# A change to a kernel

A Trainium2 kernel in Tile for eight cores. Each change is traced through the code before it is run; then its result is given, and at the end why.

## The inputs

From the reference program:

~~~python
kernel_name = 'mk_cond_resid_d1_seqx_r2_7c2c72'
_drawn_inputs = setup_float32
def setup_float32(seed: int=0):
    np.random.seed(seed)
    _w = jnp.asarray
    def _rec_inputs():
        import jax
        import jax.numpy as jnp
        _rk = jax.random.key(0)
        x = 7.22e-05 + 1 * jax.random.normal(jax.random.fold_in(_rk, 1), (32, 512, 512), jnp.float32)
        _lenS = 512 - jax.random.randint(jax.random.fold_in(_rk, 7), (32,), 0, max(1, 512 // 4) + 1, jnp.int32)
        _lenS2 = 512 - jax.random.randint(jax.random.fold_in(_rk, 8), (32,), 0, max(1, 512 // 4) + 1, jnp.int32)
        cond_512 = 0.0061147 + 1.02565 * jax.random.normal(jax.random.fold_in(_rk, 11), (32, 256), jnp.float32)
        return (x, cond_512)
    x, cond_512 = _rec_inputs()
    def _L0_cond_setup():
        import jax, jax.numpy as jnp
        import numpy as np
        import math
        HEAD_NUM = 16
        EPS = 1e-08
        def modulated_linear(x, s, aff_w, aff_b, w, b):
            style = s @ aff_w.T + aff_b
            w_mod = w[None, :, :] * style[:, None, :]
            demod = jax.lax.rsqrt(jnp.sum(w_mod * w_mod, axis=2) + EPS)
            w_mod = w_mod * demod[:, :, None]
            return jnp.einsum('bni,boi->bno', x, w_mod) + b
        key = jax.random.key(0)
        ks = jax.random.split(key, 6)
        B, N, F, S = (8, 512, 512, 256)
        return {'x': jax.random.normal(ks[0], (B, N, F), dtype=jnp.float32), 's': jax.random.normal(ks[1], (B, S), dtype=jnp.float32), 'k_aff_w': jax.random.normal(ks[2], (F, S), dtype=jnp.float32) * 0.02, 'k_aff_b': jnp.ones((F,), dtype=jnp.float32), 'k_w': jax.random.normal(ks[3], (F, F), dtype=jnp.float32) * 0.02, 'k_b': jnp.zeros((F,), dtype=jnp.float32), 'o_aff_w': jax.random.normal(ks[4], (F, S), dtype=jnp.float32) * 0.02, 'o_aff_b': jnp.ones((F,), dtype=jnp.float32), 'o_w': jax.random.normal(ks[5], (F, F), dtype=jnp.float32) * 0.02, 'o_b': jnp.zeros((F,), dtype=jnp.float32)}
    _L0_cond_all = _L0_cond_setup()
    _L0_cond_in = {k: v for k, v in _L0_cond_all.items() if k in ('k_aff_w', 'k_aff_b', 'k_w', 'k_b', 'o_aff_w', 'o_aff_b', 'o_w', 'o_b')}
    del _L0_cond_all
    return {'x': x, 'cond_512': cond_512, 'L0_cond_k_aff_w': _L0_cond_in['k_aff_w'], 'L0_cond_k_aff_b': _L0_cond_in['k_aff_b'], 'L0_cond_k_w': _L0_cond_in['k_w'], 'L0_cond_k_b': _L0_cond_in['k_b'], 'L0_cond_o_aff_w': _L0_cond_in['o_aff_w'], 'L0_cond_o_aff_b': _L0_cond_in['o_aff_b'], 'L0_cond_o_w': _L0_cond_in['o_w'], 'L0_cond_o_b': _L0_cond_in['o_b']}
def setup_float32(seed=0):
    import zlib
    import numpy as np
    out = dict(_drawn_inputs(seed))
    spreads = {'L0_cond_k_aff_b': (1.0, 0.2),
     'L0_cond_k_b': (0.0, 0.1),
     'L0_cond_o_aff_b': (1.0, 0.2),
     'L0_cond_o_b': (0.0, 0.1)}
    factors = {}
    for name, (base, spread) in spreads.items():
        noise = np.random.default_rng([zlib.crc32(name.encode()), seed]).standard_normal(out[name].shape)
        drawn = base * np.exp(spread * noise) if base else spread * noise
        out[name] = jnp.asarray(drawn.astype(out[name].dtype))
    for name, factor in factors.items():
        out[name] = (out[name] * factor).astype(out[name].dtype)
    return out
def setup_inputs():
    return {k: jnp.asarray(v).astype(jnp.bfloat16) for k, v in setup_float32(0).items()}
~~~

## The kernel

This version passes the check below.

~~~python
import numpy as np
import ml_dtypes
import concourse.tile as tile
from concourse import mybir, bass
from concourse.kernels.custom_comms.operand import get_peer_info
from concourse.libnrt import ArmIdentity
BF = mybir.dt.bfloat16
F32 = mybir.dt.float32
AL = mybir.AluOpType
AF = mybir.ActivationFunctionType
AX = mybir.AxisListType
ET = mybir.EngineType
CORES = ("core_a", "core_b", "hbm")
NCH = 4
PIECES = [[(0, 0, 512), (1, 0, 512)]] * 3 + [[(0, 0, 256), (1, 0, 256), (0, 256, 512), (1, 256, 512)]]
SCALE = 1.0 / (32.0 ** 0.5)
def input_shard_spec():
    return {"x": (CORES, None, None), "cond_512": (CORES, None)}
def _rank_pa(arm, r):
    base = arm.logical - arm.logical % 8
    for k in range(128):
        a = ArmIdentity(k, n=128)
        if a.logical == base + r:
            return a.pa
def _consts():
    c = np.zeros((128, 308), np.float32)
    c[:, 0:128] = np.eye(128)
    for k in range(128):
        for m in range(128):
            if k // 32 == m // 32:
                c[k, 128 + m] = 1.0 if k % 2 == m % 2 else 2.0 ** 80
        c[k, 256 + k % 32] = 1.0
    for k in range(128):
        c[k, 304 + (k // 32) % 2] = 1.0
    for ic in range(4):
        c[ic, 288 + ic * 4:288 + ic * 4 + 4] = 1.0
    return c.astype(ml_dtypes.bfloat16)
def kernel(tc, ins, outs):
    nc = tc.nc
    out = outs[0]
    PE, ACT, DVE, POOL, SP = nc.tensor, nc.scalar, nc.vector, nc.gpsimd, nc.sync
    x = ins["x"]
    of = out[:, :, :]
    cdram = nc.inline_tensor(_consts(), name="kconsts")
    mm = PE.matmul
    with (
        tc.sbuf_pool(name="st", bufs=1) as st,
        tc.sbuf_pool(name="db", bufs=1) as db,
        tc.psum_pool(name="ps", bufs=1) as pp,
    ):
        def bank(k):
            return pp.tile([128, 512], F32, name=f"b{k}", tag=f"b{k}")
        def bank16(k):
            return pp.tile([128, 1024], BF, name=f"h{k}", tag=f"b{k}")
        def two(k):
            return pp.tile([128, 1024], F32, name=f"w{k}", tag=f"w{k}")
        def two16(k):
            return pp.tile([128, 2048], BF, name=f"v{k}", tag=f"w{k}")
        cst = st.tile([128, 308], BF, name="cst")
        identF = st.tile([128, 128], F32, name="identF")
        cond = st.tile([4, 256], BF, name="cond")
        kb16 = st.tile([16, 4, 32], BF, name="kb16")
        abk4 = st.tile([4, 128], BF, name="abk4")
        abo4 = st.tile([4, 128], BF, name="abo4")
        obb = st.tile([128, 512], BF, name="obb")
        X = [st.tile([128, 4, 512], BF, name=f"X{i}") for i in range(2)] + [None, None]
        mk = st.tile([128, 2], F32, name="mk")
        Wk = st.tile([128, 4, 4, 512], BF, name="Wk")
        Wo = st.tile([128, 16, 512], BF, name="Wo")
        condT = st.tile([128, 2, 4], BF, name="condT")
        stk = st.tile([128, 4, 4], F32, name="stk")
        sto = st.tile([128, 4, 4], F32, name="sto")
        stk2 = st.tile([128, 4, 4], BF, name="stk2")
        lnk = st.tile([128, 16], F32, name="lnk")
        dmk = st.tile([128, 4, 4], F32, name="dmk")
        demk = st.tile([128, 16], F32, name="demk")
        kbT = st.tile([128, 16], F32, name="kbT")
        eps = st.tile([128, 1], F32, name="eps")
        V2 = st.tile([128, 16, 4, 2, 33], BF, name="V2")
        recv = {}
        for i in range(NCH):
            for k in PIECES[i]:
                recv[i, k] = st.tile([128, 7, 2, k[2] - k[1]], BF, name=f"r{i}_{k[0]}_{k[1]}")
        ident = cst[:, 0:128]
        Lm = cst[:, 128:256]
        Im = cst[:, 256:288]
        ind = cst[0:4, 288:304]
        xT, K, E, att, attT, S, T = {}, {}, {}, {}, {}, {}, {}
        order = [(i, k) for i in range(NCH) for k in PIECES[i]]
        souts = [recv[p][:] for p in order]
        def load():
            pk = T["pk"] = db.tile([128, 4096], BF, name="pk", tag="K2")
            kw = T["kw"] = pk[:, 0:2048].rearrange("p (a s) -> p a s", a=4)
            affk = T["affk"] = pk[:, 2048:3072].rearrange("p (a s) -> p a s", a=4)
            ow = T["ow"] = db.tile([128, 4, 512], BF, name="ow", tag="X2")
            ACT.dma_start(out=cst[:], in_=cdram[:, :])
            SP.dma_start(out=cond[:], in_=ins["cond_512"][:, :])
            SP.dma_start(out=affk, in_=ins["L0_cond_k_aff_w"][:, :].rearrange("(a p) s -> p a s", p=128))
            ACT.dma_start(out=abk4[:], in_=ins["L0_cond_k_aff_b"][:].rearrange("(a p) -> a p", a=4))
            SP.dma_start(out=kw, in_=ins["L0_cond_k_w"][:, :].rearrange("(a p) s -> p a s", p=128))
            loadx(0)
            ACT.dma_start(out=kb16[:], in_=ins["L0_cond_k_b"][:].rearrange("(a p) -> a p", a=16).unsqueeze(1).to_broadcast([16, 4, 32]))
            affo = T["affo"] = db.tile([128, 4, 256], BF, name="affo", tag="affo")
            SP.dma_start(out=affo[:], in_=ins["L0_cond_o_aff_w"][:, :].rearrange("(a p) s -> p a s", p=128))
            loadx(1)
            SP.dma_start(out=abo4[:], in_=ins["L0_cond_o_aff_b"][:].rearrange("(a p) -> a p", a=4))
            SP.dma_start(out=ow[:], in_=ins["L0_cond_o_w"][:, :].rearrange("(a p) s -> p a s", p=128))
            SP.dma_start(out=obb[:], in_=ins["L0_cond_o_b"][:].unsqueeze(0).to_broadcast([128, 512]))
        def loadx(i):
            if X[i] is None:
                X[i] = db.tile([128, 4, 512], BF, name=f"X{i}", tag=f"X{i}")
            SP.dma_start(out=X[i][:], in_=x[:, i * 128:(i + 1) * 128, :].rearrange("c n f -> n c f"))
        def do_xb(i):
            POOL.tensor_tensor(X[i][:], X[i][:], obb[:].unsqueeze(1).to_broadcast([128, 4, 512]), AL.add)
        def do_xT(i, ks=(4, 5)):
            xT[i] = db.tile([128, 4, 4, 128], BF, name="xT", tag="xT")
            for hf in range(2):
                b = bank16(ks[hf])
                for j in range(8):
                    ic, c = 2 * hf + j // 4, j % 4
                    PE.transpose(b[:, j * 128:(j + 1) * 128], X[i][:, c, ic * 128:(ic + 1) * 128], ident)
                dst = xT[i][:, 2 * hf:2 * hf + 2, :, :].rearrange("p a c n -> p (a c n)")
                if hf == 0:
                    ACT.copy(dst, b[:])
                else:
                    DVE.tensor_copy(dst, b[:])
        def trans_aff(a, b):
            for sc in range(2):
                for ic in range(4):
                    PE.transpose(b[:, sc * 512 + ic * 128:sc * 512 + ic * 128 + 128], a[:, ic, sc * 128:(sc + 1) * 128], ident)
        def trans_w(w, b):
            for j in range(16):
                ic, oc = j // 4, j % 4
                PE.transpose(b[:, j * 128:(j + 1) * 128], w[:, oc, ic * 128:(ic + 1) * 128], ident)
        def style(sb, ab, affT):
            mm(sb[:, 0:16], ab[:], ind, start=True, stop=False, skip_group_check=True)
            for ic in range(4):
                for sc in range(2):
                    mm(sb[:, ic * 4:ic * 4 + 4], affT[:, sc, ic * 128:(ic + 1) * 128], condT[:, sc, :], start=False, stop=(ic == 3 and sc == 1), skip_group_check=True)
        def demod(b, w2, s2, ln, dm):
            for oc in range(4):
                for ic in range(4):
                    mm(b[:, oc * 4:oc * 4 + 4], w2[:, ic, oc * 128:(oc + 1) * 128], s2[:, ic, :], start=(ic == 0), stop=(ic == 3), skip_group_check=True)
            ACT.activation(ln[:], b[:, 0:16], AF.Ln, bias=eps[:])
            ACT.activation(dm[:].rearrange("p a c -> p (a c)"), ln[:], AF.Exp, scale=-0.5)
        def shuffle(b, src, dst):
            bv = b[:, 0:16].rearrange("p (a e) -> p a e", e=4)
            for e in range(4):
                for c in range(4):
                    mm(bv[32 * c:32 * c + 32, :, e], identF[:, 32 * e:32 * e + 32], src[:, :, c], start=True, stop=True, skip_group_check=True)
            DVE.tensor_copy(dst[:], b[:, 0:16])
        def prep_k():
            affkT = T["pk"][:, 3072:4096].rearrange("p (a c) -> p a c", a=2)
            wkT = db.tile([128, 4, 512], BF, name="wkT", tag="E")
            wk2 = T["wk2"] = db.tile([128, 4, 512], BF, name="wk2", tag="att")
            b = bank16(4)
            for sc in range(2):
                PE.transpose(b[:, sc * 4:sc * 4 + 4], cond[:, sc * 128:(sc + 1) * 128], ident[0:4, 0:4])
            DVE.tensor_copy(condT[:].rearrange("p a c -> p (a c)"), b[:, 0:8])
            b = bank16(5)
            trans_aff(T["affk"], b)
            DVE.tensor_copy(T["pk"][:, 3072:4096], b[:])
            sb = bank(6)
            style(sb, abk4, affkT)
            w = two16("A")
            trans_w(T["kw"], w)
            DVE.tensor_copy(stk[:].rearrange("p a c -> p (a c)"), sb[:, 0:16])
            DVE.tensor_tensor(stk2[:], stk[:], stk[:], AL.mult)
            for hf in range(2):
                ACT.copy(wkT[:, 2 * hf:2 * hf + 2, :].rearrange("p a n -> p (a n)"), w[:, hf * 1024:(hf + 1) * 1024])
            for ic in range(4):
                for c in range(4):
                    if c == 3:
                        POOL.tensor_scalar(Wk[:, ic, c, :], wkT[:, ic, :], stk[:, ic, c:c + 1], None, op0=AL.mult)
                    else:
                        DVE.tensor_scalar(Wk[:, ic, c, :], wkT[:, ic, :], stk[:, ic, c:c + 1], None, op0=AL.mult)
            do_xT(0)
            for hf in range(2):
                ACT.activation(wk2[:, 2 * hf:2 * hf + 2, :].rearrange("p a n -> p (a n)"), w[:, hf * 1024:(hf + 1) * 1024], AF.Square)
        def prep_k2():
            b = bank(7)
            demod(b, T["wk2"], stk2, lnk, dmk)
            b = bank(6)
            mm(b[:, 0:16], kb16[:].rearrange("p a b -> p (a b)"), ident[0:16, 0:16], start=True, stop=True)
            DVE.tensor_copy(kbT[:], b[:, 0:16])
        def prep_o1():
            ow = T["ow"]
            tq = db.tile([128, 2048], BF, name="tq", tag="attT")
            affoT = tq[:, 0:1024].rearrange("p (a c) -> p a c", a=2)
            ld = T["ld"] = tq[:, 1024:2048].bitcast(F32)
            wo2 = T["wo2"] = db.tile([128, 4, 512], BF, name="wo2", tag="att")
            woT = T["woT"] = db.tile([128, 4, 512], BF, name="woT", tag="X3")
            b = bank16(4)
            trans_aff(T["affo"], b)
            DVE.tensor_copy(tq[:, 0:1024], b[:])
            for hf in range(2):
                b = bank16(5 + hf)
                for j in range(8):
                    ic, oc = 2 * hf + j // 4, j % 4
                    PE.transpose(b[:, j * 128:(j + 1) * 128], ow[:, oc, ic * 128:(ic + 1) * 128], ident)
                ACT.activation(wo2[:, 2 * hf:2 * hf + 2, :].rearrange("p a n -> p (a n)"), b[:], AF.Square)
                DVE.tensor_copy(woT[:, 2 * hf:2 * hf + 2, :].rearrange("p a n -> p (a n)"), b[:])
            sb = bank(7)
            style(sb, abo4, affoT)
            sto2 = T["sto2"] = db.tile([128, 4, 128], BF, name="sto2", tag="affo")
            DVE.tensor_copy(sto[:].rearrange("p a c -> p (a c)"), sb[:, 0:16])
            ACT.activation(sto2[:].rearrange("p a (c r) -> p (a c) r", r=32), sb[:, 0:16].unsqueeze(2).to_broadcast([128, 16, 32]), AF.Square)
            loadx(2)
        def prep_o2():
            ld, wo2, sto2 = T["ld"], T["wo2"], T["sto2"]
            b = bank(4)
            for ic in range(4):
                mm(b[:], sto2[:, ic, :], wo2[:, ic, :], start=(ic == 0), stop=(ic == 3))
            ACT.activation(ld, b[:], AF.Ln, bias=eps[:])
            ACT.activation(ld, ld, AF.Exp, scale=-0.5)
            R = T["R"] = db.tile([128, 4, 4, 4, 32], BF, name="R", tag="att")
            for ic in range(4):
                (POOL if ic % 2 else DVE).tensor_tensor(
                    R[:, ic], ident.rearrange("p (e d) -> p e d", e=4).unsqueeze(2).to_broadcast([128, 4, 4, 32]),
                    sto[:, ic, :].unsqueeze(1).unsqueeze(3).to_broadcast([128, 4, 4, 32]), AL.mult)
        def prep_o3(hs):
            ld, R, woT = T["ld"], T["R"], T["woT"]
            for h in hs:
                b = bank(4 + h % 4)
                mm(b[:], R[:, h // 4, h % 4].rearrange("p c d -> p (c d)"), woT[:, h // 4, :], start=True, stop=True)
                if h % 3 == 1:
                    ACT.copy(Wo[:, h, :], b[:])
                    POOL.tensor_tensor(Wo[:, h, :], Wo[:, h, :], ld, AL.mult)
                else:
                    DVE.tensor_tensor(Wo[:, h, :], b[:], ld, AL.mult)
        def do_kx(i, g, k, mid=None):
            if g == 0:
                K[i] = db.tile([128, 16, 4, 16, 2], BF, name="K", tag="K")
            b = bank(k)
            for hh in range(4):
                h = 4 * g + hh
                for ic in range(4):
                    for c in range(4):
                        mm(b[32 * c:32 * c + 32, hh * 128:hh * 128 + 128], Wk[:, ic, c, h * 32:h * 32 + 32], xT[i][:, ic, c, :], start=(ic == 0), stop=(ic == 3), skip_group_check=True)
            T["kxb", g] = b
        def kx_evac(i, g):
            b = T["kxb", g]
            for hh in range(4):
                h = 4 * g + hh
                ACT.activation(K[i][:, :, :, h, :].rearrange("p e q t -> p t q e"), b[:, hh * 128:hh * 128 + 128].rearrange("p (t q e) -> p t q e", q=4, t=2), AF.Identity, bias=kbT[:, h:h + 1], scale=demk[:, h:h + 1])
        def do_K2(i, hf):
            if hf == 0:
                T["K2"] = db.tile([128, 64, 2, 32], BF, name="K2", tag="K2")
            for x_ in range(2):
                DVE.tensor_scalar(T["K2"][:, hf * 32:hf * 32 + 32, x_, :], K[i][:, hf * 8:hf * 8 + 8].rearrange("p a q h t -> p (a q) (h t)"), mk[:, x_:x_ + 1], None, op0=AL.mult)
        def do_V(i):
            for hf in range(2):
                b = bank16(6 + hf)
                for j in range(8):
                    PE.transpose(b[:, j * 128:(j + 1) * 128], K[i][:, hf * 8 + j].rearrange("p q h t -> p (q h t)"), ident)
                for x_ in range(2):
                    ACT.activation(V2[:, hf * 8:hf * 8 + 8, :, x_, 0:32], b[:].rearrange("p (a c d) -> p a c d", a=8, c=4), AF.Copy, scale=mk[:, x_:x_ + 1])
        def do_S(i, cp):
            b = S[i, cp] = two("AB"[cp])
            for p in range(16):
                for q in range(4):
                    m = p * 4 + q
                    mm(b[32 * q:32 * q + 32, p * 64:p * 64 + 64], K[i][64 * cp:64 * cp + 64, p, q].rearrange("p h t -> p (h t)"),
                       T["K2"][64 * cp:64 * cp + 64, m].rearrange("p x (h t) -> p x t h", t=2), start=(p % 8 == 0), stop=False, skip_group_check=True)
            mx = db.tile([128, 32, 2], F32, name="mx", tag="mx", bufs=2)
            DVE.tensor_reduce(mx[:], b[:].rearrange("p (a t j) -> p a t j", a=32, t=2), AX.X, AL.max, negate=True)
            nm = db.tile([128, 32, 2], BF, name="nm", tag="nm", bufs=2)
            DVE.tensor_scalar(nm[:], mx[:], -1e-20, None, op0=AL.min)
            D = S[i, cp, "D"] = db.tile([128, 32, 16, 2], BF, name="D", tag="D", bufs=2)
            DVE.tensor_tensor(D[:], nm[:].unsqueeze(2).to_broadcast([128, 32, 16, 2]),
                              Im.rearrange("p (h t) -> p h t", t=2).unsqueeze(1).to_broadcast([128, 32, 16, 2]), AL.mult)
        def do_D(i, c):
            cp, f = c // 2, c % 2
            b = S[i, cp][:, f * 512:f * 512 + 512]
            D = S[i, cp, "D"][:, f * 16:f * 16 + 16, :, :]
            mm(b, Lm, D.rearrange("p a h t -> p a t h"), start=False, stop=True, skip_group_check=True)
            if c == 0:
                E[i] = db.tile([128, 2, 16, 2, 32], BF, name="E", tag="E")
            ACT.activation(E[i][:, cp, f * 8:f * 8 + 8].rearrange("p a x m -> p (a x m)"), b, AF.Exp, scale=SCALE)
        def do_AV(i, u):
            hf, qp = u // 2, u % 2
            if u == 0:
                att[i] = db.tile([128, 4, 2, 2, 2, 32, 2], BF, name="att", tag="att")
                attT[i] = db.tile([128, 16, 2, 64], BF, name="attT", tag="attT")
            b = two("AB"[u % 2])
            bv = b[:].rearrange("p (f y) -> p f y", f=2)[:, :, 0:264].rearrange("p f (x e d) -> p f x e d", x=2, d=33)
            for f in range(2):
                for e in range(4):
                    p = hf * 8 + f * 4 + e
                    for c in range(4):
                        mm(bv[32 * c:32 * c + 32, f, :, e, :], E[i][64 * qp:64 * qp + 64, c // 2, p, c % 2, :], V2[64 * qp:64 * qp + 64, p, c, :, :], start=True, stop=True, skip_group_check=True)
            bz = bv.rearrange("p f x e d -> p f (x e) d")
            rz = db.tile([128, 2, 8], F32, name="rz", tag="rz", bufs=2)
            DVE.reciprocal(rz[:], bz[:, :, :, 32])
            for f in range(2):
                DVE.tensor_tensor(att[i][:, u, :, f].rearrange("p x a d b -> p x a b d"),
                                  bz[:, f, :, 0:32].rearrange("p (x a b) d -> p x a b d", b=2, x=2),
                                  rz[:, f, :].rearrange("p (x a b) -> p x a b", b=2, x=2).unsqueeze(4).to_broadcast([128, 2, 2, 2, 32]), AL.mult)
            dst = attT[i][:].rearrange("p h t m -> p (h t m)").bitcast(F32).rearrange("p (h t qp x hf k) -> p hf qp x k t h", h=16, t=2, qp=2, x=2, hf=2)[:, hf, qp]
            DVE.transpose(dst, att[i][:, u].rearrange("p x f a d b -> p (x f a d b)").bitcast(F32))
        def O_part(i, hs, bs, o0, o1):
            for h in hs:
                for c in range(4):
                    lhs = attT[i][32 * c:32 * c + 32, h].rearrange("p t m -> p (t m)")
                    mm(bs[c][:, 0:o1 - o0], lhs, Wo[32 * c:32 * c + 32, h, o0:o1], start=(h == 0), stop=(h == 15))
        def Y(i, c0, c1, o0, o1):
            if i < NCH - 1:
                return X[i][:, c0:c1, o0:o1]
            if "Y" not in T:
                T["Y"] = db.tile([128, 2, 4, 256], BF, name="Y", tag="K")
            return T["Y"][:, o0 // 256, c0:c1, :]
        def O_evac(i, bs, o0, o1, cs):
            for c in cs:
                DVE.tensor_tensor(Y(i, c, c + 1, o0, o1)[:, 0], bs[c][:, 0:o1 - o0], X[i][:, c, o0:o1], AL.add)
        def send(cc, i, ks):
            for arm in tc.SwitchCoreId([ET.Pool, ET.SP], n=128):
                me = arm.logical % 8
                for k in ks:
                    src = Y(i, 2 * k[0], 2 * k[0] + 2, k[1], k[2])
                    sm = cc.sems[order.index((i, k))]
                    if me:
                        info = get_peer_info(arm.pa, _rank_pa(arm, 0))
                        cc.remote_dma(recv[i, k][:, me - 1], src, remote_sem=sm, pid=info.peer_pid,
                                      routing_id=info.peer_routing_id, dma_engine_mask=info.peer_dma_mask,
                                      local_sem=cc.sems[len(order)])
                        if (i, k) == order[-1]:
                            n = bin(info.peer_dma_mask).count("1")
                            cc.wait_inc(cc.sems[len(order)], n * len(order), acquire_for_writing=[X[j][:] for j in range(NCH - 1)] + [T["Y"][:]], block_collective=True)
                    else:
                        if (i, k) == order[0]:
                            cc.wait_entry_barrier(synchronizes=[recv[order[0]][:]])
                        dst = of[:, i * 128:(i + 1) * 128, k[1]:k[2]].rearrange("(r c) n f -> n r c f", c=4)
                        SP.dma_start(out=dst[:, 0, 2 * k[0]:2 * k[0] + 2, :], in_=src)
                        tot = sum(bin(get_peer_info(_rank_pa(arm, r), arm.pa).peer_dma_mask).count("1") for r in range(1, 8))
                        cc.wait_inc(sm, tot, acquire=[recv[i, k][:]])
                        for c in range(2):
                            SP.dma_start(out=dst[:, 1:8, 2 * k[0] + c, :], in_=recv[i, k][:, :, c, :])
        with tc.collective(replica_groups=[list(range(8))], shared_outs=souts, sems=len(order) + 1) as cc:
            with tc.manual_schedule(engines={ET.PE, ET.Activation, ET.DVE, ET.Pool, ET.SP}):
                ACT.preload_act_table_set("natural_log_exp_and_others")
                load()
                POOL.memset(eps[:], 1e-8)
                POOL.tensor_copy(mk[:], cst[:, 304:306])
                for x_ in range(2):
                    POOL.tensor_copy(V2[:, :, :, x_, 32], mk[:, x_:x_ + 1].unsqueeze(2).to_broadcast([128, 16, 4]))
                POOL.tensor_copy(identF[:], ident)
                prep_k()
                prep_k2()
                do_kx(0, 0, 4)
                shuffle(bank(7), dmk, demk)
                kx_evac(0, 0)
                for g in range(1, 4):
                    do_kx(0, g, 4 + g)
                    kx_evac(0, g)
                do_xb(0)
                do_xT(1)
                prep_o1()
                for i in range(NCH):
                    nx = i + 1 < NCH
                    do_K2(i, 0)
                    do_K2(i, 1)
                    do_S(i, 0)
                    if i == 0:
                        prep_o2()
                    do_V(i)
                    do_S(i, 1)
                    if nx:
                        do_xb(i + 1)
                    bs = None if i == 0 else [bank(4 + c) for c in range(4)]
                    for c in range(4):
                        if i:
                            O_part(i - 1, range(4 * c, 4 * c + 4), bs, 0, 512)
                        else:
                            prep_o3(range(4 * c, 4 * c + 4))
                        do_D(i, c)
                    if i == 0:
                        loadx(3)
                    if i:
                        O_evac(i - 1, bs, 0, 512, range(4))
                        send(cc, i - 1, PIECES[i - 1])
                    for q in range(4):
                        do_AV(i, q)
                        if nx:
                            do_kx(i + 1, q, 4 + q)
                            kx_evac(i + 1, q)
                    if i + 2 < NCH:
                        do_xT(i + 2)
                i = NCH - 1
                for half in range(2):
                    if half == 0:
                        bs = [bank(4 + c) for c in range(4)]
                    else:
                        wa, wb = two("A"), two("B")
                        bs = [wa[:, 0:512], wa[:, 512:1024], wb[:, 0:512], wb[:, 512:1024]]
                    O_part(i, range(16), bs, half * 256, half * 256 + 256)
                    for cp in range(2):
                        O_evac(i, bs, half * 256, half * 256 + 256, (2 * cp, 2 * cp + 1))
                        send(cc, i, [(cp, half * 256, half * 256 + 256)])
~~~

## The check

Each version is built for the chip and then run in the instruction-level simulator with its race detector on. The run must end, and the outputs must be finite and agree with the reference within bounds. A version can fail by a data race, a semaphore race, a deadlock, NaN or inf, wrong values, a read of memory that it has not written, or a refusal by the build. The simulator fills memory that was never written with NaN and refuses most reads of bytes that still belong to an earlier tile. Tile gives a tile its slot at its first write; tiles of one tag take their slots in the order in which the code first writes them, while other ready work may be reordered; a deadlock over slots is found when the kernel is built. The race detector takes semaphore waits and drains, with what follows from them, as order. Queue order serves between TensorE's matmuls and transposes, except in the row-tile case below; on another engine it does not order a compute instruction's write after an earlier compute instruction's read, whatever the distance. It also counts as data races, when nothing orders them, two engines on one PSUM bank and 32-partition quadrant, reads included; two matmuls from different row tiles of one tiling mode into one bank and quadrant; and two Pool instructions in which different Q7 cores both read or both write the same 16 partitions, the cores being counted from each operand's start partition. A wait on an engine's compute instruction covers its earlier compute instructions. Most reads of SBUF or PSUM bytes last written under another tensor's name are refused, padding included.

## Change 1, to the kernel above

~~~diff
--- before.py
+++ after.py
@@ -52,15 +52,12 @@
             return pp.tile([128, 512], F32, name=f"b{k}", tag=f"b{k}")
         def bank16(k):
             return pp.tile([128, 1024], BF, name=f"h{k}", tag=f"b{k}")
-        def two(k):
-            return pp.tile([128, 1024], F32, name=f"w{k}", tag=f"w{k}")
-        def two16(k):
-            return pp.tile([128, 2048], BF, name=f"v{k}", tag=f"w{k}")
         cst = st.tile([128, 308], BF, name="cst")
-        identF = st.tile([128, 128], F32, name="identF")
-        cond = st.tile([4, 256], BF, name="cond")
-        kb16 = st.tile([16, 4, 32], BF, name="kb16")
-        abk4 = st.tile([4, 128], BF, name="abk4")
+        sm = db.tile([128, 1024], BF, name="sm", tag="ld")
+        cond = sm[0:4, 0:256]
+        kb16 = sm[0:16, 256:384].rearrange("p (a b) -> p a b", a=4)
+        abk4 = sm[0:4, 384:512]
+        identF = sm[:, 512:768].bitcast(F32)
         abo4 = st.tile([4, 128], BF, name="abo4")
         obb = st.tile([128, 512], BF, name="obb")
         X = [st.tile([128, 4, 512], BF, name=f"X{i}") for i in range(2)] + [None, None]
@@ -94,13 +91,13 @@
             affk = T["affk"] = pk[:, 2048:3072].rearrange("p (a s) -> p a s", a=4)
             ow = T["ow"] = db.tile([128, 4, 512], BF, name="ow", tag="X2")
             ACT.dma_start(out=cst[:], in_=cdram[:, :])
-            SP.dma_start(out=cond[:], in_=ins["cond_512"][:, :])
+            SP.dma_start(out=cond, in_=ins["cond_512"][:, :])
             SP.dma_start(out=affk, in_=ins["L0_cond_k_aff_w"][:, :].rearrange("(a p) s -> p a s", p=128))
-            ACT.dma_start(out=abk4[:], in_=ins["L0_cond_k_aff_b"][:].rearrange("(a p) -> a p", a=4))
+            ACT.dma_start(out=abk4, in_=ins["L0_cond_k_aff_b"][:].rearrange("(a p) -> a p", a=4))
             SP.dma_start(out=kw, in_=ins["L0_cond_k_w"][:, :].rearrange("(a p) s -> p a s", p=128))
             loadx(0)
-            ACT.dma_start(out=kb16[:], in_=ins["L0_cond_k_b"][:].rearrange("(a p) -> a p", a=16).unsqueeze(1).to_broadcast([16, 4, 32]))
-            affo = T["affo"] = db.tile([128, 4, 256], BF, name="affo", tag="affo")
+            ACT.dma_start(out=kb16, in_=ins["L0_cond_k_b"][:].rearrange("(a p) -> a p", a=16).unsqueeze(1).to_broadcast([16, 4, 32]))
+            affo = T["affo"] = db.tile([128, 4, 256], BF, name="affo", tag="K", bufs=2)
             SP.dma_start(out=affo[:], in_=ins["L0_cond_o_aff_w"][:, :].rearrange("(a p) s -> p a s", p=128))
             loadx(1)
             SP.dma_start(out=abo4[:], in_=ins["L0_cond_o_aff_b"][:].rearrange("(a p) -> a p", a=4))
@@ -112,10 +109,10 @@
             SP.dma_start(out=X[i][:], in_=x[:, i * 128:(i + 1) * 128, :].rearrange("c n f -> n c f"))
         def do_xb(i):
             POOL.tensor_tensor(X[i][:], X[i][:], obb[:].unsqueeze(1).to_broadcast([128, 4, 512]), AL.add)
-        def do_xT(i, ks=(4, 5)):
+        def do_xT(i):
             xT[i] = db.tile([128, 4, 4, 128], BF, name="xT", tag="xT")
             for hf in range(2):
-                b = bank16(ks[hf])
+                b = bank16(hf)
                 for j in range(8):
                     ic, c = 2 * hf + j // 4, j % 4
                     PE.transpose(b[:, j * 128:(j + 1) * 128], X[i][:, c, ic * 128:(ic + 1) * 128], ident)
@@ -128,12 +125,12 @@
             for sc in range(2):
                 for ic in range(4):
                     PE.transpose(b[:, sc * 512 + ic * 128:sc * 512 + ic * 128 + 128], a[:, ic, sc * 128:(sc + 1) * 128], ident)
-        def trans_w(w, b):
-            for j in range(16):
-                ic, oc = j // 4, j % 4
+        def trans_w(w, b, hf):
+            for j in range(8):
+                ic, oc = 2 * hf + j // 4, j % 4
                 PE.transpose(b[:, j * 128:(j + 1) * 128], w[:, oc, ic * 128:(ic + 1) * 128], ident)
         def style(sb, ab, affT):
-            mm(sb[:, 0:16], ab[:], ind, start=True, stop=False, skip_group_check=True)
+            mm(sb[:, 0:16], ab, ind, start=True, stop=False, skip_group_check=True)
             for ic in range(4):
                 for sc in range(2):
                     mm(sb[:, ic * 4:ic * 4 + 4], affT[:, sc, ic * 128:(ic + 1) * 128], condT[:, sc, :], start=False, stop=(ic == 3 and sc == 1), skip_group_check=True)
@@ -152,7 +149,7 @@
         def prep_k():
             affkT = T["pk"][:, 3072:4096].rearrange("p (a c) -> p a c", a=2)
             wkT = db.tile([128, 4, 512], BF, name="wkT", tag="E")
-            wk2 = T["wk2"] = db.tile([128, 4, 512], BF, name="wk2", tag="att")
+            wk2 = T["wk2"] = db.tile([128, 4, 512], BF, name="wk2", tag="attT")
             b = bank16(4)
             for sc in range(2):
                 PE.transpose(b[:, sc * 4:sc * 4 + 4], cond[:, sc * 128:(sc + 1) * 128], ident[0:4, 0:4])
@@ -162,58 +159,59 @@
             DVE.tensor_copy(T["pk"][:, 3072:4096], b[:])
             sb = bank(6)
             style(sb, abk4, affkT)
-            w = two16("A")
-            trans_w(T["kw"], w)
+            w = [bank16(2), bank16(3)]
+            for hf in range(2):
+                trans_w(T["kw"], w[hf], hf)
             DVE.tensor_copy(stk[:].rearrange("p a c -> p (a c)"), sb[:, 0:16])
             DVE.tensor_tensor(stk2[:], stk[:], stk[:], AL.mult)
-            for hf in range(2):
-                ACT.copy(wkT[:, 2 * hf:2 * hf + 2, :].rearrange("p a n -> p (a n)"), w[:, hf * 1024:(hf + 1) * 1024])
-            for ic in range(4):
+            ACT.copy(wkT[:, 0:2, :].rearrange("p a n -> p (a n)"), w[0][:])
+            DVE.tensor_copy(wkT[:, 2:4, :].rearrange("p a n -> p (a n)"), w[1][:])
+            do_xT(0)
+            ACT.activation(wk2[:, 0:2, :].rearrange("p a n -> p (a n)"), wkT[:, 0:2, :].rearrange("p a n -> p (a n)"), AF.Square)
+            ACT.activation(wk2[:, 2:4, :].rearrange("p a n -> p (a n)"), wkT[:, 2:4, :].rearrange("p a n -> p (a n)"), AF.Square)
+            for ic in (2, 3, 0, 1):
                 for c in range(4):
-                    if c == 3:
+                    if (ic, c) in ((0, 3), (2, 3)):
                         POOL.tensor_scalar(Wk[:, ic, c, :], wkT[:, ic, :], stk[:, ic, c:c + 1], None, op0=AL.mult)
+                    elif (ic, c) in ((1, 3),):
+                        ACT.activation(Wk[:, ic, c, :], wkT[:, ic, :], AF.Copy, scale=stk[:, ic, c:c + 1])
                     else:
                         DVE.tensor_scalar(Wk[:, ic, c, :], wkT[:, ic, :], stk[:, ic, c:c + 1], None, op0=AL.mult)
-            do_xT(0)
-            for hf in range(2):
-                ACT.activation(wk2[:, 2 * hf:2 * hf + 2, :].rearrange("p a n -> p (a n)"), w[:, hf * 1024:(hf + 1) * 1024], AF.Square)
         def prep_k2():
             b = bank(7)
             demod(b, T["wk2"], stk2, lnk, dmk)
             b = bank(6)
-            mm(b[:, 0:16], kb16[:].rearrange("p a b -> p (a b)"), ident[0:16, 0:16], start=True, stop=True)
+            mm(b[:, 0:16], sm[0:16, 256:384], ident[0:16, 0:16], start=True, stop=True)
             DVE.tensor_copy(kbT[:], b[:, 0:16])
         def prep_o1():
             ow = T["ow"]
-            tq = db.tile([128, 2048], BF, name="tq", tag="attT")
+            tq = db.tile([128, 2048], BF, name="tq", tag="att")
             affoT = tq[:, 0:1024].rearrange("p (a c) -> p a c", a=2)
-            ld = T["ld"] = tq[:, 1024:2048].bitcast(F32)
-            wo2 = T["wo2"] = db.tile([128, 4, 512], BF, name="wo2", tag="att")
-            woT = T["woT"] = db.tile([128, 4, 512], BF, name="woT", tag="X3")
+            sto2 = T["sto2"] = tq[:, 1024:1536].rearrange("p (a b) -> p a b", a=4)
+            wo2 = T["wo2"] = db.tile([128, 4, 512], BF, name="wo2", tag="E")
+            woT = T["woT"] = db.tile([128, 4, 512], BF, name="woT", tag="attT")
             b = bank16(4)
             trans_aff(T["affo"], b)
             DVE.tensor_copy(tq[:, 0:1024], b[:])
             for hf in range(2):
                 b = bank16(5 + hf)
-                for j in range(8):
-                    ic, oc = 2 * hf + j // 4, j % 4
-                    PE.transpose(b[:, j * 128:(j + 1) * 128], ow[:, oc, ic * 128:(ic + 1) * 128], ident)
+                trans_w(ow, b, hf)
                 ACT.activation(wo2[:, 2 * hf:2 * hf + 2, :].rearrange("p a n -> p (a n)"), b[:], AF.Square)
                 DVE.tensor_copy(woT[:, 2 * hf:2 * hf + 2, :].rearrange("p a n -> p (a n)"), b[:])
             sb = bank(7)
-            style(sb, abo4, affoT)
-            sto2 = T["sto2"] = db.tile([128, 4, 128], BF, name="sto2", tag="affo")
+            style(sb, abo4[:], affoT)
             DVE.tensor_copy(sto[:].rearrange("p a c -> p (a c)"), sb[:, 0:16])
-            ACT.activation(sto2[:].rearrange("p a (c r) -> p (a c) r", r=32), sb[:, 0:16].unsqueeze(2).to_broadcast([128, 16, 32]), AF.Square)
-            loadx(2)
+            ACT.activation(tq[:, 1024:1536].rearrange("p (a r) -> p a r", r=32), sb[:, 0:16].unsqueeze(2).to_broadcast([128, 16, 32]), AF.Square)
         def prep_o2():
-            ld, wo2, sto2 = T["ld"], T["wo2"], T["sto2"]
+            wo2, sto2 = T["wo2"], T["sto2"]
+            ldt = db.tile([128, 512], F32, name="ld", tag="ld")
+            ld = T["ld"] = ldt[:]
             b = bank(4)
             for ic in range(4):
                 mm(b[:], sto2[:, ic, :], wo2[:, ic, :], start=(ic == 0), stop=(ic == 3))
             ACT.activation(ld, b[:], AF.Ln, bias=eps[:])
             ACT.activation(ld, ld, AF.Exp, scale=-0.5)
-            R = T["R"] = db.tile([128, 4, 4, 4, 32], BF, name="R", tag="att")
+            R = T["R"] = db.tile([128, 4, 4, 4, 32], BF, name="R", tag="X3")
             for ic in range(4):
                 (POOL if ic % 2 else DVE).tensor_tensor(
                     R[:, ic], ident.rearrange("p (e d) -> p e d", e=4).unsqueeze(2).to_broadcast([128, 4, 4, 32]),
@@ -223,14 +221,14 @@
             for h in hs:
                 b = bank(4 + h % 4)
                 mm(b[:], R[:, h // 4, h % 4].rearrange("p c d -> p (c d)"), woT[:, h // 4, :], start=True, stop=True)
-                if h % 3 == 1:
+                if h % 2:
                     ACT.copy(Wo[:, h, :], b[:])
                     POOL.tensor_tensor(Wo[:, h, :], Wo[:, h, :], ld, AL.mult)
                 else:
                     DVE.tensor_tensor(Wo[:, h, :], b[:], ld, AL.mult)
         def do_kx(i, g, k, mid=None):
             if g == 0:
-                K[i] = db.tile([128, 16, 4, 16, 2], BF, name="K", tag="K")
+                K[i] = db.tile([128, 16, 4, 16, 2], BF, name="K", tag="K", bufs=2)
             b = bank(k)
             for hh in range(4):
                 h = 4 * g + hh
@@ -253,51 +251,60 @@
                 b = bank16(6 + hf)
                 for j in range(8):
                     PE.transpose(b[:, j * 128:(j + 1) * 128], K[i][:, hf * 8 + j].rearrange("p q h t -> p (q h t)"), ident)
-                for x_ in range(2):
-                    ACT.activation(V2[:, hf * 8:hf * 8 + 8, :, x_, 0:32], b[:].rearrange("p (a c d) -> p a c d", a=8, c=4), AF.Copy, scale=mk[:, x_:x_ + 1])
+                src = b[:].rearrange("p (a c d) -> p a c d", a=8, c=4)
+                ACT.activation(V2[:, hf * 8:hf * 8 + 8, :, 0, 0:32], src, AF.Copy, scale=mk[:, 0:1])
+                DVE.tensor_scalar(V2[:, hf * 8:hf * 8 + 8, :, 1, 0:32], src, mk[:, 1:2], None, op0=AL.mult)
         def do_S(i, cp):
-            b = S[i, cp] = two("AB"[cp])
+            bs = S[i, cp] = [bank(2 * cp), bank(2 * cp + 1)]
             for p in range(16):
                 for q in range(4):
                     m = p * 4 + q
-                    mm(b[32 * q:32 * q + 32, p * 64:p * 64 + 64], K[i][64 * cp:64 * cp + 64, p, q].rearrange("p h t -> p (h t)"),
+                    mm(bs[p // 8][32 * q:32 * q + 32, p % 8 * 64:p % 8 * 64 + 64], K[i][64 * cp:64 * cp + 64, p, q].rearrange("p h t -> p (h t)"),
                        T["K2"][64 * cp:64 * cp + 64, m].rearrange("p x (h t) -> p x t h", t=2), start=(p % 8 == 0), stop=False, skip_group_check=True)
-            mx = db.tile([128, 32, 2], F32, name="mx", tag="mx", bufs=2)
-            DVE.tensor_reduce(mx[:], b[:].rearrange("p (a t j) -> p a t j", a=32, t=2), AX.X, AL.max, negate=True)
+        def do_max(i, cp):
+            bs = S[i, cp]
+            mx = db.tile([128, 2, 16, 2], F32, name="mx", tag="mx", bufs=2)
+            for f in range(2):
+                DVE.tensor_reduce(mx[:, f], bs[f][:].rearrange("p (a t j) -> p a t j", a=16, t=2), AX.X, AL.max, negate=True)
             nm = db.tile([128, 32, 2], BF, name="nm", tag="nm", bufs=2)
-            DVE.tensor_scalar(nm[:], mx[:], -1e-20, None, op0=AL.min)
-            D = S[i, cp, "D"] = db.tile([128, 32, 16, 2], BF, name="D", tag="D", bufs=2)
+            DVE.tensor_scalar(nm[:], mx[:].rearrange("p f a t -> p (f a) t"), -1e-20, None, op0=AL.min)
+            D = S[i, cp, "D"] = db.tile([128, 32, 16, 2], BF, name="D", tag="ld" if cp and i else "D")
             DVE.tensor_tensor(D[:], nm[:].unsqueeze(2).to_broadcast([128, 32, 16, 2]),
                               Im.rearrange("p (h t) -> p h t", t=2).unsqueeze(1).to_broadcast([128, 32, 16, 2]), AL.mult)
-        def do_D(i, c):
-            cp, f = c // 2, c % 2
-            b = S[i, cp][:, f * 512:f * 512 + 512]
-            D = S[i, cp, "D"][:, f * 16:f * 16 + 16, :, :]
-            mm(b, Lm, D.rearrange("p a h t -> p a t h"), start=False, stop=True, skip_group_check=True)
-            if c == 0:
+        def do_D(i, cp):
+            if cp == 0:
                 E[i] = db.tile([128, 2, 16, 2, 32], BF, name="E", tag="E")
-            ACT.activation(E[i][:, cp, f * 8:f * 8 + 8].rearrange("p a x m -> p (a x m)"), b, AF.Exp, scale=SCALE)
+            for f in range(2):
+                b = S[i, cp][f]
+                D = S[i, cp, "D"][:, f * 16:f * 16 + 16, :, :]
+                mm(b[:], Lm, D.rearrange("p a h t -> p a t h"), start=False, stop=True, skip_group_check=True)
+                ACT.activation(E[i][:, cp, f * 8:f * 8 + 8].rearrange("p a x m -> p (a x m)"), b[:], AF.Exp, scale=SCALE)
         def do_AV(i, u):
             hf, qp = u // 2, u % 2
             if u == 0:
                 att[i] = db.tile([128, 4, 2, 2, 2, 32, 2], BF, name="att", tag="att")
-                attT[i] = db.tile([128, 16, 2, 64], BF, name="attT", tag="attT")
-            b = two("AB"[u % 2])
-            bv = b[:].rearrange("p (f y) -> p f y", f=2)[:, :, 0:264].rearrange("p f (x e d) -> p f x e d", x=2, d=33)
+            at = att[i][:, u]
+            bs = [bank(2 * (u % 2)), bank(2 * (u % 2) + 1)]
             for f in range(2):
+                bv = bs[f][:, 0:264].rearrange("p (x e d) -> p x e d", x=2, d=33)
                 for e in range(4):
                     p = hf * 8 + f * 4 + e
                     for c in range(4):
-                        mm(bv[32 * c:32 * c + 32, f, :, e, :], E[i][64 * qp:64 * qp + 64, c // 2, p, c % 2, :], V2[64 * qp:64 * qp + 64, p, c, :, :], start=True, stop=True, skip_group_check=True)
-            bz = bv.rearrange("p f x e d -> p f (x e) d")
+                        mm(bv[32 * c:32 * c + 32, :, e, :], E[i][64 * qp:64 * qp + 64, c // 2, p, c % 2, :], V2[64 * qp:64 * qp + 64, p, c, :, :], start=True, stop=True, skip_group_check=True)
             rz = db.tile([128, 2, 8], F32, name="rz", tag="rz", bufs=2)
-            DVE.reciprocal(rz[:], bz[:, :, :, 32])
+            bz = [bs[f][:, 0:264].rearrange("p (k d) -> p k d", d=33) for f in range(2)]
             for f in range(2):
-                DVE.tensor_tensor(att[i][:, u, :, f].rearrange("p x a d b -> p x a b d"),
-                                  bz[:, f, :, 0:32].rearrange("p (x a b) d -> p x a b d", b=2, x=2),
+                DVE.reciprocal(rz[:, f], bz[f][:, :, 32])
+            for f in range(2):
+                DVE.tensor_tensor(at[:, :, f].rearrange("p x a d b -> p x a b d"),
+                                  bz[f][:, :, 0:32].rearrange("p (x a b) d -> p x a b d", b=2, x=2),
                                   rz[:, f, :].rearrange("p (x a b) -> p x a b", b=2, x=2).unsqueeze(4).to_broadcast([128, 2, 2, 2, 32]), AL.mult)
-            dst = attT[i][:].rearrange("p h t m -> p (h t m)").bitcast(F32).rearrange("p (h t qp x hf k) -> p hf qp x k t h", h=16, t=2, qp=2, x=2, hf=2)[:, hf, qp]
-            DVE.transpose(dst, att[i][:, u].rearrange("p x f a d b -> p (x f a d b)").bitcast(F32))
+        def do_T(i):
+            attT[i] = db.tile([128, 16, 2, 64], BF, name="attT", tag="attT")
+            for u in range(4):
+                hf, qp = u // 2, u % 2
+                dst = attT[i][:].rearrange("p h t m -> p (h t m)").bitcast(F32).rearrange("p (h t qp x hf k) -> p hf qp x k t h", h=16, t=2, qp=2, x=2, hf=2)[:, hf, qp]
+                DVE.transpose(dst, att[i][:, u].rearrange("p x f a d b -> p (x f a d b)").bitcast(F32))
         def O_part(i, hs, bs, o0, o1):
             for h in hs:
                 for c in range(4):
@@ -307,7 +314,7 @@
             if i < NCH - 1:
                 return X[i][:, c0:c1, o0:o1]
             if "Y" not in T:
-                T["Y"] = db.tile([128, 2, 4, 256], BF, name="Y", tag="K")
+                T["Y"] = db.tile([128, 2, 4, 256], BF, name="Y", tag="K", bufs=2)
             return T["Y"][:, o0 // 256, c0:c1, :]
         def O_evac(i, bs, o0, o1, cs):
             for c in cs:
@@ -343,7 +350,7 @@
                 POOL.tensor_copy(mk[:], cst[:, 304:306])
                 for x_ in range(2):
                     POOL.tensor_copy(V2[:, :, :, x_, 32], mk[:, x_:x_ + 1].unsqueeze(2).to_broadcast([128, 16, 4]))
-                POOL.tensor_copy(identF[:], ident)
+                POOL.tensor_copy(identF, ident)
                 prep_k()
                 prep_k2()
                 do_kx(0, 0, 4)
@@ -355,43 +362,79 @@
                 do_xb(0)
                 do_xT(1)
                 prep_o1()
+                loadx(2)
+                do_K2(0, 0)
+                do_K2(0, 1)
+                pend = []
                 for i in range(NCH):
                     nx = i + 1 < NCH
-                    do_K2(i, 0)
-                    do_K2(i, 1)
+                    def kx(g):
+                        if nx:
+                            do_kx(i + 1, g, 4 + g % 2)
+                            kx_evac(i + 1, g)
+                    def O(a, b):
+                        if i:
+                            O_part(i - 1, range(a, b), bs, 0, 512)
+                        else:
+                            prep_o3(range(a, b))
+                    if nx:
+                        do_xb(i + 1)
+                    if i > 1:
+                        O_evac(i - 2, pend, 0, 512, (0, 1))
+                    if not nx:
+                        do_T(i - 1)
                     do_S(i, 0)
+                    do_max(i, 0)
+                    if i > 1:
+                        O_evac(i - 2, pend, 0, 512, (2, 3))
+                        send(cc, i - 2, PIECES[i - 2])
+                    kx(0)
+                    do_S(i, 1)
+                    do_max(i, 1)
                     if i == 0:
                         prep_o2()
+                    elif nx:
+                        do_T(i - 1)
                     do_V(i)
-                    do_S(i, 1)
-                    if nx:
-                        do_xb(i + 1)
-                    bs = None if i == 0 else [bank(4 + c) for c in range(4)]
-                    for c in range(4):
-                        if i:
-                            O_part(i - 1, range(4 * c, 4 * c + 4), bs, 0, 512)
-                        else:
-                            prep_o3(range(4 * c, 4 * c + 4))
-                        do_D(i, c)
+                    kx(1)
+                    if not nx:
+                        bs = [bank(4 + c) for c in range(4)]
+                        O(0, 8)
+                    do_D(i, 0)
+                    if not nx:
+                        O(8, 12)
+                    do_D(i, 1)
+                    kx(2)
+                    kx(3)
+                    do_AV(i, 0)
+                    if nx:
+                        do_K2(i + 1, 0)
+                    do_AV(i, 1)
+                    if nx:
+                        do_K2(i + 1, 1)
+                    if i + 2 < NCH:
+                        do_xT(i + 2)
+                    if nx:
+                        bs = [bank(4 + c) for c in range(4)] if i else None
+                        O(0, 8)
+                    else:
+                        O(12, 16)
+                        O_evac(i - 1, bs, 0, 512, range(4))
+                        send(cc, i - 1, PIECES[i - 1])
+                    do_AV(i, 2)
+                    if nx:
+                        O(8, 12)
+                    do_AV(i, 3)
+                    if nx:
+                        O(12, 16)
+                    else:
+                        do_T(i)
+                    pend = bs
                     if i == 0:
                         loadx(3)
-                    if i:
-                        O_evac(i - 1, bs, 0, 512, range(4))
-                        send(cc, i - 1, PIECES[i - 1])
-                    for q in range(4):
-                        do_AV(i, q)
-                        if nx:
-                            do_kx(i + 1, q, 4 + q)
-                            kx_evac(i + 1, q)
-                    if i + 2 < NCH:
-                        do_xT(i + 2)
                 i = NCH - 1
                 for half in range(2):
-                    if half == 0:
-                        bs = [bank(4 + c) for c in range(4)]
-                    else:
-                        wa, wb = two("A"), two("B")
-                        bs = [wa[:, 0:512], wa[:, 512:1024], wb[:, 0:512], wb[:, 512:1024]]
+                    bs = [bank(4 * (1 - half) + c) for c in range(4)]
                     O_part(i, range(16), bs, half * 256, half * 256 + 256)
                     for cp in range(2):
                         O_evac(i, bs, half * 256, half * 256 + 256, (2 * cp, 2 * cp + 1))
~~~

### Trace

1. The diff, hunk by hunk.
 - `two`/`two16` go. PSUM is now eight 2 KiB tags b0..b7.
 - `cond`, `kb16`, `abk4` and `identF` become views of `sm` (tag "ld").
 - `affo` moves to tag "K", with bufs=2.
 - `do_xT` uses banks 0 and 1; `trans_w` works by halves.
 - `prep_k`: `wk2` to "attT", `w` in banks 2 and 3, and the Wk work is split over DVE, Pool and ACT.
 - `prep_o1`/`prep_o2`: `tq` to "att", `wo2` to "E", `woT` to "attT", `sto2` inside `tq`, `ld` its own tile, `R` to "X3".
 - `do_V` splits its evacuation between ACT and DVE.
 - `do_S` splits into `do_S` and `do_max`; "D" drops to one slot, and `D` uses "ld" for `cp and i`.
 - `do_D` goes by cp; `do_AV` uses banks 0..3; the transposes move to `do_T`.
 - The main loop is reordered, with `pend` carrying banks 4..7 into the next trip.

2. Views of `sm`. Columns: cond 0:256, kb16 256:384, abk4 384:512, identF 512:768 (256 bf16 = 128 fp32). They are disjoint. Partitions 0:4, 0:16 and 0:4 are written by the loads, and identF by `POOL.tensor_copy(identF, ident)`. Reads take the same ranges: `sm[0:16, 256:384]` is [16,128], matching the old "(a b)" order. `send` has its own local `sm`, while `prep_k2` sees the tile. No unwritten byte is read.

3. Tag "ld": `sm`, then `ldt`, then D(1,1), D(2,1), D(3,1), each 2048 B or less. The last `sm` read is identF in `shuffle`, before `prep_o2`. The last `ld` read is in `O(12, 16)` of trip 0, before `do_max(1, 1)`. Each holder dies before the next is written.

4. Tag "D" with one slot. In trip 0 both D(0,0) and D(0,1) use it, and `do_max(0, 1)` precedes `do_D(0, 0)` in code. Does DVE wait for something PE can only reach through DVE? DVE stalls at the write of D(0,1) until both matmuls of `do_D(0, 0)` have read D(0,0).
 - PE before those: S(0,0), kx(0), S(0,1), the `prep_o2` matmuls, the V transposes, kx(1).
 - The `prep_o2` matmuls need `sto2`, `wo2` (from `prep_o1`) and bank 4, freed by kx(0)'s ACT evacuation.
 - V uses banks 6 and 7, last read in `prep_o1`. kx(1) takes bank 5, last read there too.
 - `mm(b[:], Lm, ...)` goes into banks 0 and 1, whose max reads precede the stall on DVE.
 Nothing there needs DVE work after the stall: R and the V2 x=1 writes are read only by later PE work. The stall ends. In later trips cp 1 uses "ld", so only D(i,0) takes "D", after the previous trip's reads.

5. Tag "K", two slots: affo, K0, K1, K2, K3, Y. K1's first write is `kx(0)` of trip 0, and affo was last read by `trans_aff` in `prep_o1`. K2 is written in trip 1, after `do_V(0)` and S(0,*). K3 comes in trip 2 after K1's reads, and Y after K2's. Two are live at most.

6. The other tags.
 - "attT": wk2 (read in `demod`), woT (read through trip 0's `prep_o3`), attT[0] (first written by `do_T(0)` in trip 1).
 - "att": tq (sto2 read in `prep_o2`), then att[0] at AV(0,0). att[1] is written after `do_T(0)`, att[2] after `do_T(1)`, att[3] after `do_T(2)`.
 - "E": wkT, wo2, E[0]; `do_D(0, 0)` follows `prep_o2`.
 - "X3": R, then X[3], loaded after `O(12, 16)`.
 - attT[2] is written at the head of trip 3, after O_part(1) ended in trip 2; attT[3] after `O(12, 16)`.
 No cycle appears.

7. The moved K2. `do_K2(i + 1, ...)` rewrites the tile after both S(i) halves have read it, and after all four `kx` evacuations. For trip 0 it follows `prep_o1`, when `pk` has been read.

8. xT and X. `do_xT(2)` is in trip 0, after kx(3) used xT[1]; `do_xb(2)` starts trip 1. `do_xT(3)` is in trip 1 after `loadx(3)`, `do_xb(3)` in trip 2. The transposes thus read x without the bias, and the residual gets it once.

9. Banks. AV u=0 uses 0,1; u=1 uses 2,3; `do_xT` 0,1; u=2 again 0,1, each after the earlier evacuation. Row tiles: S(i,0) and AV with qp=0 stay in 0,1; S(i,1) and qp=1 in 2,3; O_part keeps row tile c in its own bank. Do two row tiles meet in one bank? Between users of a bank stands an evacuation whose release the next first write needs. In trip 2, `pend` holds 4..7: banks 4,5 are evacuated before `kx(0)`, 6,7 before `do_V`. In trip 3 `bs` is written after `do_V`. The last halves use 4..7, then 0..3.

10. Flags. Each S bank gets `start=(p % 8 == 0)` for each q, that is one clear per quadrant, and the Trainium skill's page on PSUM makes the zero region bank × quadrant. The D matmul then adds. No other matmul enters those banks in between.

11. `do_V` has ACT and DVE read one bank. Tile serializes two engines on a bank within a tensor. Their V2 outputs are disjoint at x=0 and x=1.

12. Shapes. mx[:, f] is [128,16,2] from 512 = 16·2·16; `bz[f]` is 264 = 8·33, k = (x e) as before; `at[:, :, f]` is [128,2,2,32,2]. sto2 is written as 16×32 and read as 4×128, the same bytes. `trans_w` halves put column ic·512+oc·128 where wkT and wo2 expect it. All sixteen (ic, c) of Wk are written once.

13. Space, bytes per partition padded to 32. st without recv: 640+256+1024+8192+16384+16384+8448+512 = 51840. recv: 6·14336+4·7168 = 114688. db: K2 8192, X2 and X3 8192, xT 4096, K 8192, E/att/attT 12288, D 2048, ld 2048 = 45056; mx, nm, rz 512+256+128 = 896. Total 212480 against about 212,800: about 300 B remain. The earlier version totals 211968, so growth is 512 B. It fits, narrowly, as the SBUF page states the usable size only approximately.

14. Sends keep the order 0, 1, 2, 3, each after its four evacuations: send(0) in trip 2, send(1) and send(2) in trip 3. Sources are not rewritten afterwards, and semaphore indices come from `order`, unchanged.

15. Weighing. No fault was found. The riskiest new access is the write of D(0,1) into the single "D" slot ahead of `do_D(0, 0)`; it closes because `mm(b[:], Lm, ...)` for cp 0 depends on no DVE work behind that write. The narrow space total is the second risk. The forecast is a pass.

Verdict before the run: it passes the check (chance of passing: 83 in 100).

### Result

The version passed the check.

## Why change 1 passed

A near version deadlocked:

~~~text
concourse.bass_interp.DeadlockException: Deadlock detected!
Tile X2_1330 (needed by I-1331, InstDMACopy from kernel.py::108) is waiting for a slot of tag 'X2' (without tag= or offset=, a tile's tag is its name) of pool 'db' (bufs=1); all of that tag's slots are held by R_1102.
Tile E_947 (needed by I-949, InstActivation from kernel.py::280) is waiting for a slot of tag 'E' (without tag= or offset=, a tile's tag is its name) of pool 'db' (bufs=1); all of that tag's slots are held by wo2_588.
[cut]
~~~

From that version to this one (the hunks that bear on the fault; 10 others are left out):

~~~diff
--- before.py
+++ after.py
@@ -211,5 +212,5 @@
             ACT.activation(ld, b[:], AF.Ln, bias=eps[:])
             ACT.activation(ld, ld, AF.Exp, scale=-0.5)
-            R = T["R"] = db.tile([128, 4, 4, 4, 32], BF, name="R", tag="X2")
+            R = T["R"] = db.tile([128, 4, 4, 4, 32], BF, name="R", tag="X3")
             for ic in range(4):
                 (POOL if ic % 2 else DVE).tensor_tensor(
@@ -358,6 +363,8 @@
                 do_xT(1)
                 prep_o1()
+                loadx(2)
                 do_K2(0, 0)
                 do_K2(0, 1)
+                pend = []
                 for i in range(NCH):
                     nx = i + 1 < NCH
@@ -373,9 +380,20 @@
                     if nx:
                         do_xb(i + 1)
+                    if i > 1:
+                        O_evac(i - 2, pend, 0, 512, (0, 1))
+                    if not nx:
+                        do_T(i - 1)
                     do_S(i, 0)
                     do_max(i, 0)
+                    if i > 1:
+                        O_evac(i - 2, pend, 0, 512, (2, 3))
+                        send(cc, i - 2, PIECES[i - 2])
                     kx(0)
                     do_S(i, 1)
                     do_max(i, 1)
+                    if i == 0:
+                        prep_o2()
+                    elif nx:
+                        do_T(i - 1)
                     do_V(i)
                     kx(1)
@@ -384,13 +402,17 @@
                         O(0, 8)
                     do_D(i, 0)
-                    kx(2)
                     if not nx:
                         O(8, 12)
                     do_D(i, 1)
+                    kx(2)
                     kx(3)
-                    if i == 0:
-                        prep_o2()
                     do_AV(i, 0)
+                    if nx:
+                        do_K2(i + 1, 0)
                     do_AV(i, 1)
+                    if nx:
+                        do_K2(i + 1, 1)
+                    if i + 2 < NCH:
+                        do_xT(i + 2)
                     if nx:
                         bs = [bank(4 + c) for c in range(4)] if i else None
@@ -402,18 +424,13 @@
                     do_AV(i, 2)
                     if nx:
-                        do_K2(i + 1, 0)
                         O(8, 12)
                     do_AV(i, 3)
                     if nx:
-                        do_K2(i + 1, 1)
                         O(12, 16)
+                    else:
+                        do_T(i)
+                    pend = bs
                     if i == 0:
-                        loadx(2)
                         loadx(3)
-                    if i + 2 < NCH:
-                        do_xT(i + 2)
-                    if i and nx:
-                        O_evac(i - 1, bs, 0, 512, range(4))
-                        send(cc, i - 1, PIECES[i - 1])
                 i = NCH - 1
                 for half in range(2):
~~~

The likeliest break was the single slot of tag "E". `wo2` takes it in `prep_o1` and keeps it until the matmuls of `prep_o2` have read it. `E[0]` needs that slot at the first Exp of `do_D(0, 0)`. In this version `prep_o2()` stands before `do_V(i)` and `do_D(i, 0)`, so the reads are issued first, and bank 4 has been freed by the kx(0) evacuation queued ahead on ACT.

The near version called `prep_o2()` only after `do_D(i, 0)`, `kx(2)`, `do_D(i, 1)` and `kx(3)`. Its message names the first link: `E_947` waits while `wo2_588` holds the slot. The rest is likely, from the code: the `prep_o2` matmul into bank 4 needs the kx(2) evacuation, and that sits on ACT behind the stalled Exp. ACT waits for PE and PE waits for ACT.

The `X2_1330` wait on `R_1102` is likely downstream. `loadx(2)` needed R's slot, and R's readers in `prep_o3` never ran. Here R shares "X3" instead; `loadx(2)` runs before the loop and `loadx(3)` after `O(12, 16)`.

The deciding rule comes from the message and the stated slot rule: where a tag has a single slot (bufs=1), a tile's first write waits until that slot is released. The build found the deadlock, so no program reached a chip.

The trace in hindsight. The forecast was right. Step 6 decided it with "`do_D(0, 0)` follows `prep_o2`", and step 4 supplied the bank 4 release that completes the argument. Step 15 ranked D's slot as riskiest; the near run broke at tag "E" instead.

Step 14 is false in "each after its four evacuations". For chunk 3 each send follows its own two, `(2 * cp, 2 * cp + 1)`; the first send of that chunk comes after two in all. Its piece covers just those two, so nothing breaks.

Step 13 recounts to 212480 bytes, about 300 under about 212,800 and 512 above the earlier 211968. The pass settles its doubt that this fits the build, and the doubt over D's single slot.

To carry over. When a setup tile borrows a loop tile's single-slot tag, check that its last reader is issued before the loop tile's first write, and that the reader's PSUM bank is not freed by an instruction queued behind that write.
